# A change to a kernel

A Trainium2 kernel in raw Bass for eight cores. Each change is traced through the code before it is run; then its result is given, and at the end why.

## The inputs

From the reference program:

~~~python
kernel_name = 'mk_flamingo_gated_d4_seqx_r8_3bc8b9'
~~~

The reference program's inputs, by name, type and shape, before any split over the cores:

~~~text
x: float32 [16, 64, 512]
ctx_4096: float32 [16, 64, 512]
mask_1x1xSxS2_ff0: float32 [1, 1, 64, 64]
g_xattn: float32 [4]
g_ffn: float32 [4]
L0_xattn_Wq: float32 [512, 512]
L0_xattn_bq: float32 [512]
L0_xattn_Wk: float32 [512, 512]
L0_xattn_bk: float32 [512]
L0_xattn_Wv: float32 [512, 512]
L0_xattn_bv: float32 [512]
L0_ffn_router_w: float32 [8, 512]
L0_ffn_router_b: float32 [8]
L0_ffn_A: float32 [8, 16, 512]
L0_ffn_Bm: float32 [8, 512, 16]
L1_xattn_Wq: float32 [512, 512]
L1_xattn_Wk: float32 [512, 128]
L1_xattn_Wv: float32 [512, 128]
L1_xattn_Wo: float32 [512, 512]
L1_ffn_W: float32 [512, 512]
L1_ffn_bias: float32 [512]
L1_ffn_A: float32 [16, 16, 512]
L1_ffn_Bf: float32 [16, 512, 16]
L1_ffn_coeffs: float32 [16]
L1_ffn_scales: float32 [16]
L2_xattn_q_proj_w: float32 [4096, 512]
L2_xattn_k_proj_w: float32 [1024, 512]
L2_xattn_v_proj_w: float32 [1024, 512]
L2_xattn_o_proj_w: float32 [512, 4096]
L2_xattn_q_norm_w: float32 [128]
L2_xattn_k_norm_w: float32 [128]
L2_ffn_w_gate: float32 [1376, 512]
L2_ffn_w_up: float32 [1376, 512]
L2_ffn_w_down: float32 [512, 1376]
L3_xattn_Wq: float32 [1536, 512]
L3_xattn_Wk: float32 [384, 512]
L3_xattn_Wv: float32 [384, 512]
L3_xattn_Wo: float32 [512, 1536]
L3_ffn_w_gate_up: float32 [2752, 512]
L3_ffn_w_down: float32 [512, 1376]
~~~

## The kernel

This version passes the check below. Parts that the changes do not touch are left out, as marked.

~~~python
from contextlib import ExitStack
import numpy as np
import concourse.bass as bass
from concourse import mybir
F32 = mybir.dt.float32
F32R = mybir.dt.float32r
ALU = mybir.AluOpType
ACT = mybir.ActivationFunctionType
AX = mybir.AxisListType
CORES = 8
P = 128
B, S, D = 16, 64, 512
TOK = B * S
T = TOK // P
KC = D // P
HALF = TOK // 2
OWN_B = B // CORES
assert OWN_B * S == P and T == CORES
EPS = 1e-5
# ... lines 20 to 22 left out
E_BUFS = 3
F0_E, F0_R, F0_SCALING = 8, 16, 8.0 / 16
F0_N = F0_E + P
L1_KV, L1_REP, L1_HD = 8, 4, 16
F1_ER = 256
FF = 1376
FF_CUTS = [(0, 512), (512, 512), (1024, FF - 1024)]
FF_BLOCKS = -(-FF // P)
REP = 4
L2_KV, L2_HD = 8, 128
L3_KV, L3_HD = 4, 96
L3_KVD = L3_KV * L3_HD
PIECE = 2048
# ... lines 36 to 45 stand in the diff
    down = [(f"d{c}", 2, -(-n // P) * D) for c, (_, n) in enumerate(FF_CUTS)]
    return gate_up + down
FF_PIECES = ff_pieces()
# ... lines 49 to 56 left out
    for layer, groups in ((2, L2_KV), (3, L3_KV)):
# ... lines 58 to 60 left out
    at = queue.index(("ring", "l2q6"))
# ... lines 62 to 82 left out
def carve(region, sizes, at=0):
    parts = {}
    for name, shape in sizes.items():
        n = int(np.prod(shape))
        part = region[:, at:at + n]
        if len(shape) > 1:
            axes = "abcd"[:len(shape)]
            part = part.rearrange(f"p ({' '.join(axes)}) -> p {' '.join(axes)}", **dict(zip(axes, shape)))
        parts[name] = part
        at += n
    return parts, at
class Ring:
    def __init__(self, psum, banks, ready, drained):
        self.psum, self.banks, self.ready, self.drained = psum, banks, ready, drained
        self.at, self.n = {}, 0
    def fill(self, pe, key):
        n, depth = self.n, len(self.banks)
        self.at[key] = n
        self.n += 1
        if n >= depth:
            pe.wait_ge(self.drained[n % depth], n // depth)
        return self.psum[:, self.banks[n % depth], :]
    def filled(self, eng, key):
        n = self.at[key]
        eng.wait_ge(self.ready, n + 1)
        return self.psum[:, self.banks[n % len(self.banks)], :]
    def bank(self, key):
        return self.psum[:, self.banks[self.at[key] % len(self.banks)], :]
    def out(self, key):
        return self.drained[self.at[key] % len(self.banks)]
    def copied(self, eng, key):
        n, depth = self.at[key], len(self.banks)
        eng.wait_ge(self.drained[n % depth], n // depth + 1)
def build(nc, x_d, ctx_d, l0w_d, stream_d, f2_d, params_d, consts_d, out):
# ... lines 117 to 124 left out
    with ExitStack() as top:
        def sb(name, shape, dt=F32, scope=top):
            return scope.enter_context(nc.sbuf_tensor(name, shape, dt))
        def sem(name):
            return top.enter_context(nc.semaphore(name))
        psum = top.enter_context(nc.psum_tensor("psum", [P, 8, 512], F32))
        X = sb("X", [P, D])
        xn = sb("xn", [P, 2, D])
        xT = sb("xT", [P, KC, P])
        ctx_own = sb("ctx_own", [P, KC, P])
# ... lines 135 to 137 left out
        ln_stats = sb("ln_stats", [P, T, 6])
        ln_mv = sb("ln_mv", [P, T, 2])
# ... lines 140 to 145 stand in the diff
        er_w = sb("er_w", [P, 2])
        qk_norm = sb("qk_norm", [P, 1])
# ... lines 148 to 159 left out
        A_COLS, B_COLS = 20 * TOK, 17 * TOK + TOK // 2
        with ExitStack() as s:
            area_a = sb("area_a", [P, A_COLS], F32, s)
# ... lines 163 to 185 left out
        l2_k, l2_v, l2_vs, l2_kr, l2_sq, l2_kss, l2_kms, l2_rk = (m[n] for n in ("l2_k", "l2_v", "l2_vs", "l2_kr", "l2_sq", "l2_kss", "l2_kms", "l2_rk"))
        l1, a1 = carve(area_a, {"k": (2, P), "vt": (P,), "v": (OWN_B, 4, 2 * L1_HD), "q": (L1_REP, P), "d": (4, 2 * L1_REP, S),
                                "pt": (4, L1_REP, P), "o": (L1_REP, P), "gb": (D,),
                                "mx": (4, 8), "sm": (4, 8), "rs": (4, 8)}, a0)
        f0, _ = carve(area_a, {"h": (P,), "logit": (F0_E,), "p": (F0_E,), "m": (1,), "beats": (F0_E, F0_E), "ties": (F0_E, F0_E),
# ... lines 191 to 194 left out
        f1, a1f = carve(area_a, {"at": (2, D)}, a1)
# ... lines 196 to 198 left out
        l2, a5 = carve(area_a, {"q": (L2_KV, REP, P), "qs": (TURN_LAG + 1, REP, L2_HD), "d": (2, REP, S), "pt": (2, 2, P), "o": (2, REP, P), "sq": (REP, L2_HD),
                                "ss": (L2_KV, REP), "rms": (L2_KV, REP), "rq": (L2_KV, REP), "mx": (2, REP), "sm": (2, REP), "rs": (2, REP)}, a0)
# ... lines 201 to 210 stand in the diff
        def const(name):
            at, n = CONST[name]
            return consts[:, at:at + n]
        def param(name):
            at, n = PARAM[name]
            return params[:, at:at + n]
        ident_in, consts_in, params_in, more_params_in, own_in = (sem(n) for n in ("ident_in", "consts_in", "params_in", "more_params_in", "own_in"))
        x_in = [sem(f"x_in{i}") for i in range(2)]
        ctx_in_sem = [sem(f"ctx_in{i}") for i in range(2 * KC)]
        wk_in_sem = [sem(f"wk_in{i}") for i in range(KC)]
        wq_in_sem = [sem(f"wq_in{i}") for i in range(2)]
        ring_in = [sem(f"ring_in{i}") for i in range(SLOTS)]
# ... lines 223 to 228 stand in the diff
        l0_below_ready, l0_f_ready, l0_part_ready, l0_fs_ready, l0_p_ready = (sem(f"l0_{n}") for n in ("below_ready", "f_ready", "part_ready", "fs_ready", "p_ready"))
        pool_chain = sem("pool_chain")
        f0_shifted, f0_exp, f0_hw_ready = sem("f0_shifted"), sem("f0_exp"), sem("f0_hw_ready")
        v_zeroed, zeroed, zeros_read = sem("v_zeroed"), sem("zeroed"), sem("zeros_read")
        l2_k_meaned, l2_rk_ready, l2_ks_ready, qk_ready = (sem(n) for n in ("l2_k_meaned", "l2_rk_ready", "l2_ks_ready", "qk_ready"))
# ... lines 234 to 240 stand in the diff
        dve_chain = sem("dve_chain")
        stored = sem("stored")
        gemm = Ring(psum, (0, 1), sem("gemm_ready"), [sem(f"gemm_drained{i}") for i in range(2)])
        turn = Ring(psum, (4, 5), sem("turn_ready"), [sem(f"turn_drained{i}") for i in range(2)])
        quad = Ring(psum, (2, 3, 6, 7), sem("quad_ready"), [sem(f"quad_drained{i}") for i in range(4)])
# ... lines 246 to 261 left out
        def _(pe):
            ident, ones, swap, pair = (const(n) for n in ("ident", "ones", "swap", "pair"))
            def product(dst, terms, first=True, last=True):
                for n, (lhs, rhs) in enumerate(terms):
                    mm = nc.tensor.matmul(dst, lhs, rhs, start=first and n == 0, stop=last and n == len(terms) - 1)
                return mm
# ... lines 268 to 275 left out
            def keep_warm(dst, n):
                for _ in range(n):
                    mm = nc.tensor.matmul(dst, ident, consts[:, 0:D], start=True, stop=True)
                return mm
            def turn_x(i):
                for half in range(2):
                    dst = turn.fill(pe, ("ln", i, half))
                    if half == 0 and LN_WARM[i]:
                        keep_warm(dst, LN_WARM[i])
                    pe.wait_ge(xn_ready, T + 2 * (i - 1) + half + 1)
                    for kc in range(2):
                        at = (2 * half + kc) * P
                        mm = nc.tensor.transpose(dst[:, kc * P:(kc + 1) * P], xn[:, 0, at:at + P], ident)
                    mm.then_inc(turn.ready, 1)
            def turned(i):
                for half in range(2):
                    turn.copied(pe, ("ln", i, half))
# ... lines 293 to 411 left out
            def l2_rows(ring_, m, half, chunks=range(KC)):
                w = weights(f"l2{m}{half}")
                key = ("l2" + m, half)
                dst = ring_.fill(pe, key) if chunks[0] == 0 else ring_.bank(key)
                mm = product(dst, [(ctx_own[:, kc, :], w[:, kc * D:(kc + 1) * D]) for kc in chunks], chunks[0] == 0, chunks[-1] == KC - 1)
                if chunks[-1] == KC - 1:
                    mm.then_inc(ring_.ready, 1)
                    read_by(f"l2{m}{half}", ring_)
# ... lines 420 to 440 left out
            for i in range(4):
# ... lines 442 to 469 stand in the diff
            for r in range(L1_REP):
# ... lines 471 to 476 stand in the diff
                for kc in range(KC):
                    mm = nc.tensor.transpose(dst[:, kc * P:(kc + 1) * P], w[:, kc * F1_ER + c * P:kc * F1_ER + (c + 1) * P], ident)
                mm.then_inc(gemm.ready, 1)
            def f1_merge(kc, parts=range(3)):
                ab, w = weights("f1ab"), weights("f1w")
                for c in range(2):
                    gemm.copied(pe, ("f1at", c))
                key = ("f1w", kc)
                dst = quad.fill(pe, key) if parts[0] == 0 else quad.bank(key)
                terms = [(f1["at"][:, c, kc * P:(kc + 1) * P], ab[:, KC * F1_ER + c * D:KC * F1_ER + (c + 1) * D]) for c in range(2)]
                terms.append((ident, w[:, kc * D:(kc + 1) * D]))
                mm = product(dst, [terms[i] for i in parts], parts[0] == 0, parts[-1] == 2)
                if parts[-1] == 2:
                    mm.then_inc(quad.ready, 1)
# ... lines 491 to 516 left out
            f1_merge(2, range(0, 1))
            l1_turn(2)
# ... lines 519 to 525 stand in the diff
                    tok = slice(b * S, (b + 1) * S)
                    mm = nc.tensor.matmul(dst[32 * g:32 * g + 32, :].rearrange("p (r n) -> p r n", r=L1_REP)[:, :, tok], l1["v"][:, b, g, :],
# ... lines 528 to 531 left out
            dst = gemm.fill(pe, "l1y")
# ... lines 533 to 548 stand in the diff
                product(dst[:, 0:n_q], [(xT[:, kc, :], w[:, kc * n_q:(kc + 1) * n_q]) for kc in range(KC)]).then_inc(quad.ready, 1)
# ... lines 550 to 554 left out
                    mm = nc.tensor.transpose(dst[0:hd, h * P:(h + 1) * P], a["qs"][:, j % a["qs"].shape[1], h, :], ident)
# ... lines 556 to 601 left out
            def l2_attention():
# ... lines 603 to 619 left out
                outputs(2, l2, L2_KV - 2, L2_HD, L2_KV, l2_o_read, range(0, 2))
                l2_values(L2_KV - 1)
# ... lines 622 to 627 stand in the diff
            l2_attention()
            def feed_forward(layer):
                split = layer == 2
# ... lines 631 to 636 left out
                def done(name, ring_):
                    if not split:
                        read_by(f"f3{name}", ring_)
                def gate_up(c):
# ... lines 641 to 649 stand in the diff
                        done(f"{m}{c}", quad)
# ... lines 651 to 659 left out
                def down(c):
# ... lines 661 to 665 left out
                    last = c == len(FF_CUTS) - 1
# ... lines 667 to 678 left out
                down(0)
# ... lines 680 to 690 stand in the diff
                for j in range(L3_KV):
                    mm = nc.tensor.transpose(dst[0:L3_HD, j * P:(j + 1) * P], l3["kt"][:, s, j * L3_HD:(j + 1) * L3_HD], ident)
# ... lines 693 to 705 left out
            def l3_values(j):
# ... lines 707 to 711 left out
                for b in range(OWN_B):
                    tok = slice(b * S, (b + 1) * S)
                    mm = nc.tensor.matmul(dst[0:L3_HD, :, tok], l3["v"][:, b, j * L3_HD:(j + 1) * L3_HD], l3["pt"][:, j % 2, :, tok], start=True, stop=True)
# ... lines 715 to 725 stand in the diff
            group_queries(3, 0, REP * L3_HD)
            l3_turn_keys(1)
# ... lines 728 to 735 stand in the diff
            l3_scores(0)
# ... lines 737 to 805 left out
        def _(pool):
# ... lines 807 to 811 left out
            def root(i, at, n=1):
                pool.wait_ge(var_ready, i + 1)
                nc.gpsimd.tensor_tensor(ln_rstd[:, at:at + n], ln_ve[:, at:at + n], minus_half[:, 0:n], ALU.pow).then_inc(rstd_ready, 1)
# ... lines 815 to 822 left out
            def link(ins):
                nonlocal adds
                adds += 1
                ins.then_inc(pool_chain, 1)
                pool.wait_ge(pool_chain, adds)
# ... lines 828 to 843 left out
            nc.gpsimd.memset(l1["v"], 0.0).then_inc(v_zeroed, 1)
            l0_total(2)
            def l2_key_norm(half):
                (gemm, quad)[half].copied(pool, ("l2k", half))
                nc.gpsimd.tensor_scalar(l2_kms[:, half, :], l2_kss[:, half, :], 1.0 / L2_HD, EPS, ALU.mult, ALU.add).then_inc(l2_k_meaned, 1)
                pool.wait_ge(l2_k_meaned, half + 1)
                nc.gpsimd.tensor_tensor(l2_rk[:, half, :], l2_kms[:, half, :], minus_half[:, :], ALU.pow).then_inc(l2_rk_ready, 1)
# ... lines 851 to 873 stand in the diff
            def copy(dst, src, function=ACT.Copy, **kw):
                return nc.scalar.activation(dst, src, function, **kw)
            def evacuate(ring_, key, dst, src, function=ACT.Copy, **kw):
                copy(dst, src, function, **kw).then_inc(ring_.out(key), 1)
            def by_chunk(ap):
                return ap.rearrange("p (k n) -> p k n", n=P)
            def ln_half(i, half):
                return by_chunk(turn.filled(act, ("ln", i, half))[:, 0:D // 2])
# ... lines 882 to 982 left out
            def l2_keys(half):
                key = ("l2k", half)
                ring_ = (gemm, quad)[half]
                src = ring_.filled(act, key)
                if half:
                    gemm.copied(act, ("l2k", 0))
                for j in range(4):
                    copy(l2_sq[:, j, :], src[:, j * L2_HD:(j + 1) * L2_HD], ACT.Square, accum_out=l2_kss[:, half, j:j + 1])
                evacuate(ring_, key, l2_kr[:, half, :], src)
            def l2_rows(ring_, key, dst, half):
                evacuate(ring_, key, dst[:, 4 * half:4 * half + 4, :].rearrange("p j d -> p (j d)"), ring_.filled(act, key))
# ... lines 994 to 996 left out
            def turned(i):
                for half in range(2):
# ... lines 999 to 1026 stand in the diff
                evacuate(gemm, ("f1at", c), f1["at"][:, c, :], gemm.filled(act, ("f1at", c)), scale=er_w[:, c:c + 1])
            def f1_merged(kc):
                evacuate(quad, ("f1w", kc), f1["w"][:, kc, :], quad.filled(act, ("f1w", kc)))
# ... lines 1030 to 1036 stand in the diff
            f1_turned(1)
            l1_exps(0)
# ... lines 1039 to 1052 left out
            def f2_ternary(i):
                _, _, at, n, _ = f2_at[FF_PIECES[i][0]]
                act.wait_ge(rounded, i + 1)
                copy(f2_t[:, at:at + n], f2_w[:, at:at + n], bias=-MAGIC).then_inc(f2_ready, 1)
# ... lines 1057 to 1074 left out
            def l2_squares(j):
# ... lines 1076 to 1078 left out
                for h in range(REP):
                    ins = copy(l2["sq"][:, h, :], src[:, h * L2_HD:(h + 1) * L2_HD], ACT.Square, accum_out=l2["ss"][:, j, h:h + 1])
# ... lines 1081 to 1085 left out
            def l2_attention():
                for i in range(L2_KV + L2_LAG + 2):
# ... lines 1088 to 1092 left out
                        turned_queries(2, l2, i - TURN_LAG, L2_HD)
                    if L2_LAG + 1 <= i <= L2_KV + L2_LAG:
# ... lines 1095 to 1108 stand in the diff
                return [(P, at // P, whole)] + ([(n % P, at // P + whole, 1)] if n % P else [])
            def feed_forward(layer):
                by_act, other, function = ("u", "g", ACT.Copy) if layer == 2 else ("g", "u", ACT.Silu)
                def half_product(c):
                    n = FF_CUTS[c][1]
                    key = (by_act, layer, c)
# ... lines 1115 to 1121 stand in the diff
                    for rows, at, n in blocks(c):
                        first = (at - FF_CUTS[c][0] // P) * P
                        ins = copy(dst[0:rows, at:at + n, :], src[0:rows, first:first + n * P].rearrange("p (a n) -> p a n", a=n))
                    ins.then_inc(f2_h_hi if layer == 2 else turn.out(("h", layer, c)), 1)
                half_product(0)
                half_product(1)
                hidden(0)
# ... lines 1129 to 1159 stand in the diff
            l3_rows(1)
            turned_queries(3, l3, 1, L3_HD)
# ... lines 1162 to 1179 left out
        def _(dve):
            V = nc.vector
            steps = 0
            def mark(ins):
                nonlocal steps
                steps += 1
                ins.then_inc(dve_chain, 1)
            def settle():
                dve.wait_ge(dve_chain, steps)
            def link(ins):
                mark(ins)
                settle()
            def stats(x, t=0):
                link(V.bn_stats(ln_stats[:, t, :], x))
                link(V.bn_aggr(ln_mv[:, t, :], ln_stats[:, t, :]))
                return V.tensor_scalar(ln_ve[:, t:t + 1], ln_mv[:, t, 1:2], EPS, None, ALU.add)
            def inverse(i):
# ... lines 1197 to 1212 stand in the diff
                    toks = slice(half * HALF, (half + 1) * HALF)
                    dve.wait_ge(ctx_hi_done, 2 * kc + half + 1)
                    V.tensor_tensor(ctx_lo[:, kc, toks], ctx_in[:, kc, toks], ctx_hi[:, kc, toks], ALU.subtract).then_inc(ctx_ready, 1)
            def l0_stats(t):
                if t % 4 == 0:
                    dve.wait_ge(x_in[t // 4], (2 - t // 4) * 16)
                ins = stats(tile_rows(t), t)
                if t % 2:
                    ins.then_inc(var_ready, 1)
# ... lines 1222 to 1301 left out
            V.tensor_tensor(l0_fs[:, :, :], l0_f[:, :, :], l0_part[:, :, :], ALU.mult).then_inc(l0_fs_ready, 1)
            e = l0_own[:, 0:4 * (HT - 1), :].rearrange("p (g r) q -> p g r q", r=4)
            mark(V.tensor_tensor(e, e, l0_f[:, :, :].unsqueeze(2).to_broadcast([P, HT - 1, 4, S]), ALU.mult))
            V.tensor_reduce(out=l0_red[:, :], in_=quad.filled(dve, "l0sum").rearrange("p (n q) -> p q n", n=8), axis=AX.X, op=ALU.add).then_inc(quad.out("l0sum"), 1)
            quad.copied(dve, "l0sum")
            link(V.reciprocal(l0_rs[:, :], l0_red[:, :]))
            dve.wait_ge(l0_exp, PAIRS - 2 + 4)
# ... lines 1309 to 1319 stand in the diff
            dve.wait_ge(f0_exp, 1)
# ... lines 1321 to 1327 left out
            link(V.tensor_reduce(out=f0["rank"], in_=f0["beats"], axis=AX.X, op=ALU.add))
# ... lines 1329 to 1339 stand in the diff
                V.tensor_tensor(d, src, mx.unsqueeze(2).to_broadcast([P, n, keys]), ALU.subtract).then_inc(ring_.out(key), 1)
            def softmax_back(d, sm, rs, n, keys, ready):
                link(V.tensor_reduce(out=sm, in_=d, axis=AX.X, op=ALU.add))
                link(V.reciprocal(rs, sm))
                V.tensor_tensor(d, d, rs.unsqueeze(2).to_broadcast([P, n, keys]), ALU.mult).then_inc(ready, 1)
# ... lines 1345 to 1347 left out
            def l1_back(g):
                dve.wait_ge(l1_exp, g + 1)
                if g < 3:
                    link(V.tensor_reduce(out=l1["sm"][:, g, :], in_=l1["d"][:, g, :, :], axis=AX.X, op=ALU.add))
                    V.reciprocal(l1["rs"][:, g, :], l1["sm"][:, g, :]).then_inc(l1_rs_ready, 1)
# ... lines 1353 to 1359 left out
            l1_front(3)
# ... lines 1361 to 1372 stand in the diff
            def f2_scales():
                V.tensor_scalar(w_scale[:, :], turn.filled(dve, "abs")[:, 0:3], 1.0 / (FF * D), None, ALU.mult).then_inc(turn.out("abs"), 1)
# ... lines 1375 to 1380 left out
            def f2_round(i):
                _, m, at, n, _ = f2_at[FF_PIECES[i][0]]
                w = f2_w[:, at:at + n]
                link(V.tensor_scalar(w, w, w_inv[:, m:m + 1], MAGIC, ALU.mult, ALU.add))
                V.tensor_scalar(w, w, MAGIC - 1.0, MAGIC + 1.0, ALU.max, ALU.min).then_inc(rounded, 1)
            def l2_queries(j):
# ... lines 1387 to 1393 stand in the diff
                src = quad.filled(dve, key)[:, 0:REP * S].rearrange("p (h k) -> p h k", h=REP)
                V.tensor_tensor(d, src, param("mask").unsqueeze(1).to_broadcast([P, REP, S]), ALU.add).then_inc(quad.out(key), 1)
                quad.copied(dve, key)
                link(V.tensor_reduce(out=mx, in_=d, axis=AX.X, op=ALU.max))
                V.tensor_tensor(d, d, mx.unsqueeze(2).to_broadcast([P, REP, S]), ALU.subtract).then_inc(l2_shifted, 1)
# ... lines 1399 to 1401 left out
            def l2_attention():
                for i in range(L2_KV + L2_LAG):
# ... lines 1404 to 1407 left out
                    if i == 0:
# ... lines 1409 to 1418 stand in the diff
                V.tensor_copy(l3["qs"][:, j % 2, :, :], src).then_inc(quad.out(key), 1)
# ... lines 1420 to 1424 left out
            def feed_forward(layer):
                by_act, other = ("u", "g") if layer == 2 else ("g", "u")
                def hidden(c):
# ... lines 1428 to 1434 stand in the diff
                    key = ("h", layer, c)
                    src = turn.filled(dve, key)
                    dve.wait_ge(f2_h_hi, c + 1)
                    for i in range(-(-n // P)):
                        rows, blk = min(P, n - i * P), at // P + i
                        ins = V.tensor_tensor(ff["lo"][0:rows, blk, :], src[0:rows, i * P:(i + 1) * P], ff["hi"][0:rows, blk, :], ALU.subtract)
                    ins.then_inc(turn.out(key), 1)
# ... lines 1442 to 1446 left out
                if layer == 2:
# ... lines 1448 to 1454 stand in the diff
                src = turn.filled(dve, key)[:, 0:D // 2].rearrange("p (k n) -> p k n", n=P)
# ... lines 1456 to 1462 stand in the diff
            l3_queries(2)
# ... lines 1464 to 1468 left out
            l3_front(2)
# ... lines 1470 to 1476 stand in the diff
def cols(m):
# ... lines 1478 to 1485 left out
    for c, (at, n) in enumerate(FF_CUTS):
# ... lines 1487 to 1530 left out
        at, n = PARAM[name]
# ... lines 1532 to 1538 left out
        at, n = CONST[name]
        consts[:, at:at + n] = a
    maps = []
    for core in range(CORES):
# ... lines 1543 to 1552 left out
    ins = [nc.dram_tensor(n, a.shape, mybir.dt.from_np(a.dtype), kind="ExternalInput").ap() for n, a in maps[0].items()]
# ... lines 1554 to 1557 left out
~~~

## The check

Each version is built for the chip and then run in the instruction-level simulator with its race detector on. The run must end, and the outputs must be finite and agree with the reference within bounds. A version can fail by a data race, a semaphore race, a deadlock, NaN or inf, wrong values, a read of memory that it has not written, or a refusal by the build. The simulator fills memory that was never written with NaN and refuses most reads of bytes that still belong to an earlier tile.

## Change 1, to the kernel above

~~~diff
--- before.py
+++ after.py
@@ -36,10 +36,9 @@
 RING, RING_MORE = 4, 2
 SLOTS = RING + RING_MORE
 START_WARM = 4
-LN_WARM = {1: 0, 2: 0, 3: 0, 4: 0, 5: 0, 6: 0, 7: 4}
+LN_WARM = {1: 0, 2: 0, 3: 0, 4: 0, 5: 0, 6: 0, 7: 1}
 L2_LAG = 5
 TURN_LAG = 2
-F2_WARM = 1
 MAGIC = 1.5 * 2.0 ** 23
 def ff_pieces():
     gate_up = [(f"{m}{c}", i, KC * n) for c, (_, n) in enumerate(FF_CUTS) for i, m in enumerate("gu")]
@@ -140,6 +139,8 @@
         ln_ve = sb("ln_ve", [P, T])
         ln_rstd = sb("ln_rstd", [P, T])
         minus_half = sb("minus_half", [P, REP])
+        ln_sum = sb("ln_sum", [P, T])
+        ln_by = sb("ln_by", [P, T])
         warm = sb("warm", [P, 16])
         tanh_g = sb("tanh_g", [P, 8])
         gate = sb("gate", [P, 4])
@@ -201,10 +202,10 @@
         ff, a2 = carve(area_a, {"e": (2, D), "h": (3, D), "t": (FF_BLOCKS, P)}, a0)
         m, a3 = carve(area_ar, {"hi": (FF_BLOCKS, P), "lo": (FF_BLOCKS, P), "x_hi": (KC, P), "x_lo": (KC, P)}, a2)
         ff.update(m)
-        l3, a4 = carve(area_a, {"k": (L3_KV, OWN_B, 2, S), "v": (OWN_B, L3_KVD), "xs": (KC, P),
+        l3, a4 = carve(area_a, {"k": (L3_KV, OWN_B, 2, S), "v": (OWN_B, L3_KVD),
                                 "qs": (2, REP, L3_HD), "q": (L3_KV, REP, P), "d": (2, REP, P), "pt": (2, REP, P), "o": (2, REP, P),
                                 "mx": (2, REP), "sm": (2, REP), "rs": (2, REP)}, a0)
-        m, a9 = carve(area_a, {"kt": (2, L3_KVD)}, 14 * TOK)
+        m, a9 = carve(area_a, {"kt": (2, L3_KVD), "cs": (KC, P)}, 14 * TOK)
         l3.update(m)
         assert max(a3, a4, a5) <= 14 * TOK and a9 <= 16 * TOK
         f2_w, f2_t = area_b, area_br
@@ -223,6 +224,7 @@
         f2_in = [sem(f"f2_in{i}") for i in range(len(FF_PIECES))]
         wk_hi_done, wq_hi_done, ctx_hi_done = sem("wk_hi_done"), sem("wq_hi_done"), sem("ctx_hi_done")
         wk_ready, wq_ready, ctx_ready = sem("wk_ready"), sem("wq_ready"), sem("ctx_ready")
+        ln_by_ready = sem("ln_by_ready")
         exponent_ready, var_ready, rstd_ready, xn_ready, x_hi_done = (sem(n) for n in ("exponent_ready", "var_ready", "rstd_ready", "xn_ready", "x_hi_done"))
         tanh_ready, er_ready = sem("tanh_ready"), sem("er_ready")
         l0_first_ready, l0_m_ready, mx_ready, l0_exp, l0_added, l0_own_ready = (sem(n) for n in ("l0_first_ready", "l0_m_ready", "mx_ready", "l0_exp", "l0_added", "l0_own_ready"))
@@ -234,7 +236,7 @@
         l1_exp, l1_rs_ready, l1_p_ready, l1_p_last = (sem(n) for n in ("l1_exp", "l1_rs_ready", "l1_p_ready", "l1_p_last"))
         l2_vs_in, f1_gb_ready = sem("l2_vs_in"), sem("f1_gb_ready")
         l2_squared, l2_meaned, l2_rq_ready, l2_shifted, l2_exp, l2_p_ready, l2_o_read = (sem(f"l2_{n}") for n in ("squared", "meaned", "rq_ready", "shifted", "exp", "p_ready", "o_read"))
-        l3_xs_ready, l3_exp, l3_p_ready, l3_o_read = (sem(f"l3_{n}") for n in ("xs_ready", "exp", "p_ready", "o_read"))
+        l3_cs_ready, l3_exp, l3_p_ready, l3_o_read = (sem(f"l3_{n}") for n in ("cs_ready", "exp", "p_ready", "o_read"))
         abs_ready, abs_row_ready, w_scaled = sem("abs_ready"), sem("abs_row_ready"), sem("w_scaled")
         rounded, f2_ready = sem("rounded"), sem("f2_ready")
         f2_x_hi, f2_h_hi, ff_d_read = sem("f2_x_hi"), sem("f2_h_hi"), sem("ff_d_read")
@@ -442,28 +444,30 @@
                 y = dst.rearrange("p (d h) -> p h d", h=L0_H)[:, 4 * i:4 * i + 4, :]
                 mm = nc.tensor.transpose(y, l0_out[:, i * P:(i + 1) * P], ident)
             mm.then_inc(turn.ready, 1)
-            l2_rows(gemm, "k", 0, range(1, KC))
-            dst = gemm.fill(pe, "l1vs")
+            l2_rows(gemm, "k", 0, range(1, 2))
+            dst = quad.fill(pe, "l1vs")
             gemm.copied(pe, "l1kv")
-            nc.tensor.matmul(dst[:, 0:P], swap, l1["vt"], start=True, stop=True).then_inc(gemm.ready, 1)
-            l2_rows(quad, "k", 1, range(0, 1))
+            nc.tensor.matmul(dst[:, 0:P], swap, l1["vt"], start=True, stop=True).then_inc(quad.ready, 1)
             turn_x(1)
+            l2_rows(gemm, "k", 0, range(2, 3))
             w = weights("f0")
-            dst = gemm.fill(pe, "f0h")
+            dst = quad.fill(pe, "f0h")
             turned(1)
-            product(dst[:, 0:F0_N], [(xT[:, kc, :], w[:, kc * F0_N:(kc + 1) * F0_N]) for kc in range(KC)]).then_inc(gemm.ready, 1)
-            l2_rows(quad, "k", 1, range(1, KC))
-            l2_rows(quad, "v", 0, range(0, 1))
+            product(dst[:, 0:F0_N], [(xT[:, kc, :], w[:, kc * F0_N:(kc + 1) * F0_N]) for kc in range(KC)]).then_inc(quad.ready, 1)
+            l2_rows(gemm, "k", 0, range(3, KC))
+            l2_rows(quad, "k", 1, range(0, 3))
             dst = turn.fill(pe, "f0t")
             pe.wait_ge(f0_hw_ready, 1)
             nc.tensor.transpose(dst[:, 0:P], f0["hw"], ident).then_inc(turn.ready, 1)
+            l2_rows(quad, "k", 1, range(3, KC))
             w = weights("f0")
             dst = gemm.fill(pe, "f0y")
             turn.copied(pe, "f0t")
             nc.tensor.matmul(dst, f0["t"], w[:, KC * F0_N:KC * F0_N + D], start=True, stop=True).then_inc(gemm.ready, 1)
             read_by("f0", gemm)
-            l2_rows(quad, "v", 0, range(1, KC))
+            l2_rows(quad, "v", 0, range(0, 2))
             turn_x(2)
+            l2_rows(quad, "v", 0, range(2, 3))
             w = weights("l1q")
             dst = gemm.fill(pe, "l1q")
             turned(2)
@@ -471,6 +475,7 @@
                 mm = product(dst[:, r * P:(r + 1) * P], [(w[:, kc * D + r * P:kc * D + (r + 1) * P], xT[:, kc, :]) for kc in range(KC)])
             mm.then_inc(gemm.ready, 1)
             read_by("l1q", gemm)
+            l2_rows(quad, "v", 0, range(3, KC))
             def f1_turn(c):
                 w = weights("f1ab")
                 dst = gemm.fill(pe, ("f1at", c))
@@ -519,7 +524,7 @@
             l1_turn(3)
             f1_merge(2, range(1, 2))
             dst = gemm.fill(pe, "l1o")
-            gemm.copied(pe, "l1vs")
+            quad.copied(pe, "l1vs")
             for g in range(4):
                 turn.copied(pe, ("l1t", g))
                 for b in range(OWN_B):
@@ -533,16 +538,18 @@
             gemm.copied(pe, "l1o")
             product(dst, [(l1["o"][:, r, :], w[:, r * D:(r + 1) * D]) for r in range(L1_REP)]).then_inc(gemm.ready, 1)
             read_by("l1o", gemm)
-            f1_merge(3)
+            f1_merge(3, range(0, 2))
+            turn_x(3)
+            f1_merge(3, range(2, 3))
             read_by("f1ab", quad)
             read_by("f1w", quad)
-            turn_x(3)
             dst = gemm.fill(pe, "f1y")
             turned(3)
             for kc in range(KC):
                 quad.copied(pe, ("f1w", kc))
-            product(dst, [(xT[:, kc, :], f1["w"][:, kc, :]) for kc in range(KC)]).then_inc(gemm.ready, 1)
-            l2_rows(gemm, "v", 1)
+                mm = product(dst, [(xT[:, kc, :], f1["w"][:, kc, :])], kc == 0, kc == KC - 1)
+            mm.then_inc(gemm.ready, 1)
+            l2_rows(gemm, "v", 1, range(0, 2))
             def group_queries(layer, j, n_q):
                 w = weights(f"l{layer}q{j}")
                 dst = quad.fill(pe, ("q", layer, j))
@@ -622,6 +629,7 @@
                 outputs(2, l2, L2_KV - 2, L2_HD, L2_KV, l2_o_read, range(2, REP))
                 outputs(2, l2, L2_KV - 1, L2_HD, L2_KV, l2_o_read)
             turn_x(4)
+            l2_rows(gemm, "v", 1, range(2, KC))
             l2_turn_keys(0)
             l2_turn_keys(1)
             turned(4)
@@ -641,9 +649,6 @@
                     n = FF_CUTS[c][1]
                     for m in "gu":
                         dst = quad.fill(pe, (m, layer, c))
-                        if split and m == "g" and c == 0:
-                            keep_warm(dst, F2_WARM)
-                            turned(5)
                         w = matrix(f"{m}{c}")
                         xs = (ff["x_hi"], ff["x_lo"]) if split else (xT,)
                         product(dst[:, 0:n], [(x[:, kc, :], w[:, kc * n:(kc + 1) * n]) for kc in range(KC) for x in xs]).then_inc(quad.ready, 1)
@@ -680,11 +685,14 @@
                 turn_h(2)
                 down(1)
                 down(2)
-            def l3_product(m, s, x):
-                dst = quad.fill(pe, ("l3" + m, s))
+            def l3_product(m, s, x, chunks=range(KC)):
+                key, first, last = ("l3" + m, s), chunks[0] == 0, chunks[-1] == KC - 1
+                dst = quad.fill(pe, key) if first else quad.bank(key)
                 w2 = [weights(f"l3kv{i}") for i in range(2)]
                 at = "kv".index(m)
-                product(dst[:, 0:L3_KVD], [(x[:, kc, :], w2[kc // 2][:, (kc % 2 * 2 + at) * L3_KVD:(kc % 2 * 2 + at + 1) * L3_KVD]) for kc in range(KC)]).then_inc(quad.ready, 1)
+                mm = product(dst[:, 0:L3_KVD], [(x[:, kc, :], w2[kc // 2][:, (kc % 2 * 2 + at) * L3_KVD:(kc % 2 * 2 + at + 1) * L3_KVD]) for kc in chunks], first, last)
+                if last:
+                    mm.then_inc(quad.ready, 1)
             def l3_turn_keys(s):
                 dst = turn.fill(pe, ("l3kt", s))
                 quad.copied(pe, ("l3k", s))
@@ -715,11 +723,15 @@
                 mm.then_inc(quad.ready, 1)
             def l3_outputs(j, heads=range(REP)):
                 outputs(3, l3, j, L3_HD, L3_KV, l3_o_read, heads)
-            l3_product("k", 0, ctx_own)
+            l3_product("k", 0, ctx_own, range(0, 2))
             turn_x(5)
+            l3_product("k", 0, ctx_own, range(2, KC))
+            turned(5)
             feed_forward(2)
-            l3_product("v", 0, ctx_own)
+            pe.wait_ge(l3_cs_ready, 2)
+            l3_product("v", 0, l3["cs"], range(0, 2))
             turn_x(6)
+            l3_product("v", 0, l3["cs"], range(2, KC))
             l3_turn_keys(0)
             turned(6)
             l3_product("k", 1, xT)
@@ -728,8 +740,7 @@
             group_queries(3, 1, REP * L3_HD)
             turn_queries(3, l3, 0, L3_HD)
             group_queries(3, 2, REP * L3_HD)
-            pe.wait_ge(l3_xs_ready, 2)
-            l3_product("v", 1, l3["xs"])
+            l3_product("v", 1, xT)
             for i in range(2):
                 read_by(f"l3kv{i}", quad)
             turn_queries(3, l3, 1, L3_HD)
@@ -851,23 +862,40 @@
                 pool.wait_ge(l2_rk_ready, half + 1)
                 k = l2_kr[:, half, :].rearrange("p (j d) -> p j d", j=4)
                 nc.gpsimd.tensor_tensor(k, k, l2_rk[:, half, :].unsqueeze(2).to_broadcast([P, 4, L2_HD]), ALU.mult).then_inc(l2_ks_ready, 1)
-            root(T // 2, 0)
+            def root_by(i, factor, other=1.0):
+                at = slice(i, i + 1)
+                pool.wait_ge(rstd_ready, T // 2 + i)
+                nc.gpsimd.tensor_scalar(ln_by[:, at], ln_rstd[:, at], factor, other, ALU.mult, ALU.mult).then_inc(ln_by_ready, 1)
+            root(T // 2, 1)
             l2_key_norm(0)
             l2_key_norm(1)
-            root(T // 2 + 1, 0)
+            root(T // 2 + 1, 2)
+            root_by(2, L1_HD ** -0.5)
             for g in range(3):
                 d, rs = l1["d"][:, g, :, :], l1["rs"][:, g, :]
                 pool.wait_ge(l1_rs_ready, g + 1)
                 nc.gpsimd.tensor_tensor(d, d, rs.unsqueeze(2).to_broadcast([P, 8, S]), ALU.mult).then_inc(l1_p_ready, 1)
-            root(T // 2 + 2, 0)
-            root(T // 2 + 3, 0)
+            root(T // 2 + 2, 3)
+            pool.wait_ge(tanh_ready, 1)
+            root_by(3, tanh_g[:, 5:6])
+            pool.wait_ge(abs_ready, len(FF_PIECES))
+            pool.wait_ge(own_in, 16)
+            for half in range(2):
+                here, there = slice(half * S, (half + 1) * S), slice((1 - half) * S, (2 - half) * S)
+                nc.gpsimd.tensor_copy(l3["cs"][:, :, here], ctx_own[:, :, there]).then_inc(l3_cs_ready, 1)
+            root(T // 2 + 3, 4)
+            root_by(4, ln_rstd[:, 4:5], 1.0 / L2_HD)
+            pool.wait_ge(ln_by_ready, 3)
             for j in range(L2_KV):
                 pool.wait_ge(l2_squared, j + 1)
-                nc.gpsimd.tensor_scalar(l2["rms"][:, j, :], l2["ss"][:, j, :], 1.0 / L2_HD, EPS, ALU.mult, ALU.add).then_inc(l2_meaned, 1)
+                nc.gpsimd.tensor_scalar(l2["rms"][:, j, :], l2["ss"][:, j, :], ln_by[:, 4:5], EPS, ALU.mult, ALU.add).then_inc(l2_meaned, 1)
                 pool.wait_ge(l2_meaned, j + 1)
                 nc.gpsimd.tensor_tensor(l2["rq"][:, j, :], l2["rms"][:, j, :], minus_half[:, :], ALU.pow).then_inc(l2_rq_ready, 1)
-            for i in range(4, 7):
-                root(T // 2 + i, 0)
+            root(T // 2 + 4, 5)
+            root_by(5, ln_rstd[:, 5:6])
+            root(T // 2 + 5, 6)
+            root_by(6, L3_HD ** -0.5)
+            root(T // 2 + 6, 7)
         @block.scalar
         def _(act):
             loads = 0
@@ -999,28 +1027,28 @@
                     evacuate(turn, ("ln", i, half), xT[:, 2 * half:2 * half + 2, :], ln_half(i, half))
             def l1_values():
                 act.wait_ge(v_zeroed, 1)
-                src = gemm.filled(act, "l1vs")
+                src = quad.filled(act, "l1vs")
                 gemm.copied(act, "l1kv")
                 for b in range(OWN_B):
                     for i in range(2):
                         part = slice(i * S, (i + 1) * S)
                         rows = (l1["vt"] if i == b else src[:, 0:P])[part, :].rearrange("p (g i d) -> p g i d", g=4, i=2)[:, :, i, :]
                         ins = copy(l1["v"][part, b, :, i * L1_HD:(i + 1) * L1_HD], rows)
-                ins.then_inc(gemm.out("l1vs"), 1)
+                ins.then_inc(quad.out("l1vs"), 1)
             for b in range(2):
                 src = quad.filled(act, ("l0o", b))[:, 0:4 * S].rearrange("p (i q) -> p i q", i=4)
                 evacuate(quad, ("l0o", b), l0_out.rearrange("p (i b q) -> p i b q", i=4, b=2)[:, :, b, :], src)
-            l2_keys(0)
             turned(1)
-            l1_values()
             act.wait_ge(f0_shifted, 1)
             copy(f0["p"], f0["p"], ACT.Exp).then_inc(f0_exp, 1)
+            l2_keys(0)
+            l1_values()
+            evacuate(turn, "f0t", f0["t"], turn.filled(act, "f0t")[:, 0:P])
             l2_keys(1)
-            evacuate(turn, "f0t", f0["t"], turn.filled(act, "f0t")[:, 0:P])
-            l2_rows(quad, ("l2v", 0), l2_v, 0)
             turned(2)
             f2_abs("l1q")
             evacuate(gemm, "l1q", l1["q"].rearrange("p r n -> p (r n)"), gemm.filled(act, "l1q"))
+            l2_rows(quad, ("l2v", 0), l2_v, 0)
             def f1_turned(c):
                 if c == 0:
                     act.wait_ge(er_ready, 1)
@@ -1030,7 +1058,8 @@
             def l1_exps(g):
                 quad.copied(act, ("l1s", g))
                 d = l1["d"][:, g, :, :]
-                copy(d, d, ACT.Exp, scale=L1_HD ** -0.5).then_inc(l1_exp, 1)
+                act.wait_ge(ln_by_ready, 1)
+                copy(d, d, ACT.Exp, scale=ln_by[:, 2:3]).then_inc(l1_exp, 1)
             def l1_turned(g):
                 evacuate(turn, ("l1t", g), l1["pt"][:, g, :, :].rearrange("p r n -> p (r n)"), turn.filled(act, ("l1t", g)))
             f1_turned(0)
@@ -1095,14 +1124,15 @@
                         turned_weights(2, l2, i - L2_LAG - 1)
                     if L2_LAG <= i < L2_KV + L2_LAG:
                         l2_exps(i - L2_LAG)
-                    if 1 <= i <= L2_LAG:
+                    if 1 <= i <= L2_LAG - 1:
                         f2_ternary(i - 1)
-                    if L2_KV < i <= L2_KV + 4:
-                        f2_ternary(L2_LAG + i - L2_KV - 1)
+                    if L2_KV < i <= L2_KV + 5:
+                        f2_ternary(L2_LAG + i - L2_KV - 2)
             def l3_exps(j):
                 d = l3["d"][:, j % 2, :, :]
                 quad.copied(act, ("s", 3, j))
-                copy(d, d, ACT.Exp, scale=L3_HD ** -0.5).then_inc(l3_exp, 1)
+                act.wait_ge(ln_by_ready, 5)
+                copy(d, d, ACT.Exp, scale=ln_by[:, 6:7]).then_inc(l3_exp, 1)
             def blocks(c):
                 at, n = FF_CUTS[c]
                 whole = n // P
@@ -1115,7 +1145,11 @@
                     src = quad.filled(act, key)
                     if c >= 2:
                         quad.copied(act, (other, layer, c - 2))
-                    evacuate(quad, key, ff["e"][:, c % 2, 0:n], src[:, 0:n], function)
+                    scale = {}
+                    if layer == 3:
+                        act.wait_ge(rstd_ready, T // 2 + 7)
+                        scale = {"scale": ln_rstd[:, 7:8]}
+                    evacuate(quad, key, ff["e"][:, c % 2, 0:n], src[:, 0:n], function, **scale)
                 def hidden(c):
                     src = turn.filled(act, ("h", layer, c))
                     dst = ff["hi"] if layer == 2 else ff["t"]
@@ -1129,31 +1163,29 @@
                 half_product(2)
                 hidden(1)
                 hidden(2)
+            def l3_scale(s, rows=slice(0, P)):
+                if s == 0:
+                    return {}
+                act.wait_ge(rstd_ready, T // 2 + 6)
+                return {"scale": ln_rstd[rows, 6:7]}
             def l3_keys(s):
-                evacuate(quad, ("l3k", s), l3["kt"][:, s, :], quad.filled(act, ("l3k", s))[:, 0:L3_KVD])
+                evacuate(quad, ("l3k", s), l3["kt"][:, s, :], quad.filled(act, ("l3k", s))[:, 0:L3_KVD], **l3_scale(s))
             def l3_rows(s):
                 src = quad.filled(act, ("l3v", s))
-                copy(l3["v"][0:S, s, :], src[0:S, 0:L3_KVD])
-                evacuate(quad, ("l3v", s), l3["v"][S:P, 1 - s, :], src[S:P, 0:L3_KVD])
+                copy(l3["v"][0:S, 1 - s, :], src[0:S, 0:L3_KVD], **l3_scale(s, slice(0, S)))
+                evacuate(quad, ("l3v", s), l3["v"][S:P, s, :], src[S:P, 0:L3_KVD], **l3_scale(s, slice(S, P)))
             def l3_turned_keys(s):
                 src = turn.filled(act, ("l3kt", s))[0:L3_HD, :].rearrange("p (j b k) -> p j b k", j=L3_KV, b=2)
-                copy(l3["k"][0:L3_HD, :, 0, s, :], src[:, :, 0, :])
-                evacuate(turn, ("l3kt", s), l3["k"][0:L3_HD, :, 1, 1 - s, :], src[:, :, 1, :])
+                copy(l3["k"][0:L3_HD, :, 0, 1 - s, :], src[:, :, 0, :])
+                evacuate(turn, ("l3kt", s), l3["k"][0:L3_HD, :, 1, s, :], src[:, :, 1, :])
             l2_attention()
             l3_keys(0)
             for half in range(2):
                 copy(ff["x_hi"][:, 2 * half:2 * half + 2, :], ln_half(5, half)).then_inc(f2_x_hi, 1)
             feed_forward(2)
+            turned(6)
+            l3_turned_keys(0)
             l3_rows(0)
-            for half in range(2):
-                src, chunks = ln_half(6, half), slice(2 * half, 2 * half + 2)
-                evacuate(turn, ("ln", 6, half), xT[:, chunks, :], src)
-            l3_turned_keys(0)
-            for half in range(2):
-                src, chunks = xT[:, 2 * half:2 * half + 2, :], slice(2 * half, 2 * half + 2)
-                turn.copied(act, ("ln", 6, half))
-                copy(l3["xs"][:, chunks, 0:S], src[:, :, S:P])
-                copy(l3["xs"][:, chunks, S:P], src[:, :, 0:S]).then_inc(l3_xs_ready, 1)
             l3_keys(1)
             l3_turned_keys(1)
             turned_queries(3, l3, 0, L3_HD)
@@ -1197,16 +1229,17 @@
                 dve.wait_ge(rstd_ready, i + 1)
             def normalise(x, slot, t=0):
                 V.tensor_scalar(xn[:, slot, :], x, ln_mv[:, t, 0:1], ln_rstd[:, t:t + 1], ALU.subtract, ALU.mult).then_inc(xn_ready, 1)
+            def add_to_x(ring_, key, g, i=None):
+                src = ring_.filled(dve, key)
+                total = {} if i is None else {"accum_out": ln_sum[:, i:i + 1]}
+                V.scalar_tensor_tensor(out=X[:, :], in0=src, scalar=g, in1=X[:, :], op0=ALU.mult, op1=ALU.add, **total).then_inc(ring_.out(key), 1)
+                ring_.copied(dve, key)
             def layer_norm(i):
-                stats(X[:, :]).then_inc(var_ready, 1)
-                inverse(T // 2 + i - 1)
                 for half in range(2):
                     cols = slice(half * D // 2, (half + 1) * D // 2)
-                    V.tensor_scalar(xn[:, 0, cols], X[:, cols], ln_mv[:, 0, 0:1], ln_rstd[:, 0:1], ALU.subtract, ALU.mult).then_inc(xn_ready, 1)
-            def add_to_x(ring_, key, g):
-                src = ring_.filled(dve, key)
-                V.scalar_tensor_tensor(out=X[:, :], in0=src, scalar=g, in1=X[:, :], op0=ALU.mult, op1=ALU.add).then_inc(ring_.out(key), 1)
-                ring_.copied(dve, key)
+                    V.scalar_tensor_tensor(out=xn[:, 0, cols], in0=ln_sum[:, i:i + 1].to_broadcast([P, D // 2]), scalar=-1.0 / D, in1=X[:, cols],
+                                           op0=ALU.mult, op1=ALU.add).then_inc(xn_ready, 1)
+                stats(X[:, :], i).then_inc(var_ready, 1)
             V.memset(xn[:, 0, :], 0.0).then_inc(zeroed, 1)
             for kc in range(KC):
                 for half in range(2):
@@ -1309,11 +1342,12 @@
             last = (PAIRS - 2) % E_BUFS
             for h, n, e in ((0, 8, l0_own[:, 0:8, :]), (8, 4, l0_own[:, 8:12, :]), (12, 4, l0_e[:, last:last + 2, :, 0, :].rearrange("p b r q -> p (b r) q"))):
                 V.tensor_tensor(l0_own[:, h:h + n, :], e, l0_rs[:, :].unsqueeze(1).to_broadcast([P, n, S]), ALU.mult).then_inc(l0_p_ready, 1)
-            add_to_x(turn, "l0y", tanh_g[:, 0:1])
+            add_to_x(turn, "l0y", tanh_g[:, 0:1], 1)
             layer_norm(1)
-            src = gemm.filled(dve, "f0h")
-            mark(V.tensor_tensor(f0["logit"], src[:, 0:F0_E], param("router_b"), ALU.add))
-            V.tensor_copy(f0["h"], src[:, F0_E:F0_N]).then_inc(gemm.out("f0h"), 1)
+            src = quad.filled(dve, "f0h")
+            inverse(T // 2)
+            mark(V.scalar_tensor_tensor(out=f0["logit"], in0=src[:, 0:F0_E], scalar=ln_rstd[:, 1:2], in1=param("router_b"), op0=ALU.mult, op1=ALU.add))
+            V.tensor_copy(f0["h"], src[:, F0_E:F0_N]).then_inc(quad.out("f0h"), 1)
             settle()
             link(V.tensor_reduce(out=f0["m"], in_=f0["logit"], axis=AX.X, op=ALU.max))
             V.tensor_scalar(f0["p"], f0["logit"], f0["m"], None, ALU.subtract).then_inc(f0_shifted, 1)
@@ -1329,11 +1363,11 @@
             link(V.scalar_tensor_tensor(out=f0["w"], in0=f0["rank"], scalar=1.5, in1=f0["p"], op0=ALU.is_lt, op1=ALU.mult))
             link(V.tensor_reduce(out=f0["m"], in_=f0["w"], axis=AX.X, op=ALU.add))
             link(V.reciprocal(f0["m"], f0["m"]))
-            link(V.tensor_scalar(f0["w"], f0["w"], f0["m"], None, ALU.mult))
-            gemm.copied(dve, "f0h")
+            link(V.tensor_scalar(f0["w"], f0["w"], f0["m"], ln_rstd[:, 1:2], ALU.mult, ALU.mult))
+            quad.copied(dve, "f0h")
             V.tensor_tensor(f0["hw"].rearrange("p (e r) -> p e r", e=F0_E), f0["h"].rearrange("p (e r) -> p e r", e=F0_E),
                             f0["w"].unsqueeze(2).to_broadcast([P, F0_E, F0_R]), ALU.mult).then_inc(f0_hw_ready, 1)
-            add_to_x(gemm, "f0y", gate[:, 0:1])
+            add_to_x(gemm, "f0y", gate[:, 0:1], 2)
             layer_norm(2)
             def softmax_front(ring_, key, src, d, mx, n, keys):
                 link(V.tensor_reduce(out=mx, in_=src, axis=AX.X, op=ALU.max))
@@ -1361,12 +1395,13 @@
             l1_back(2)
             l1_back(3)
             V.tensor_scalar(l1["gb"], param("f1_bias"), tanh_g[:, 5:6], None, ALU.mult).then_inc(f1_gb_ready, 1)
-            add_to_x(gemm, "l1y", tanh_g[:, 1:2])
+            add_to_x(gemm, "l1y", tanh_g[:, 1:2], 3)
             layer_norm(3)
             dve.wait_ge(f1_gb_ready, 1)
             dve.wait_ge(xn_ready, T + 6)
             link(V.tensor_tensor(X[:, :], X[:, :], l1["gb"], ALU.add))
-            add_to_x(gemm, "f1y", tanh_g[:, 5:6])
+            dve.wait_ge(ln_by_ready, 2)
+            add_to_x(gemm, "f1y", ln_by[:, 3:4], 4)
             layer_norm(4)
             dve.wait_ge(abs_ready, len(FF_PIECES))
             V.tensor_reduce(out=abs_row[:, :], in_=abs_part[:, :, :], axis=AX.X, op=ALU.add).then_inc(abs_row_ready, 1)
@@ -1387,7 +1422,8 @@
                 key = ("q", 2, j)
                 src = quad.filled(dve, key).rearrange("p (h d) -> p h d", h=REP)
                 dve.wait_ge(l2_rq_ready, j + 1)
-                V.tensor_tensor(l2["qs"][:, j % (TURN_LAG + 1), :, :], src, l2["rq"][:, j, :].unsqueeze(2).to_broadcast([P, REP, L2_HD]), ALU.mult).then_inc(quad.out(key), 1)
+                V.scalar_tensor_tensor(out=l2["qs"][:, j % (TURN_LAG + 1), :, :], in0=src, scalar=ln_rstd[:, 4:5],
+                                       in1=l2["rq"][:, j, :].unsqueeze(2).to_broadcast([P, REP, L2_HD]), op0=ALU.mult, op1=ALU.mult).then_inc(quad.out(key), 1)
             def l2_front(j):
                 key = ("s", 2, j)
                 d, mx = l2["d"][:, j % 2, :, :], l2["mx"][:, j % 2, :]
@@ -1409,10 +1445,10 @@
                         f2_scales()
                     if i >= L2_LAG:
                         back(l2, i - L2_LAG, S, l2_exp, l2_p_ready)
-                    if i < L2_LAG:
+                    if i < L2_LAG - 1:
                         f2_round(i)
-                    if L2_KV <= i < L2_KV + 4:
-                        f2_round(L2_LAG + i - L2_KV)
+                    if L2_KV <= i < L2_KV + 5:
+                        f2_round(L2_LAG + i - L2_KV - 1)
             def l3_queries(j):
                 key = ("q", 3, j)
                 src = quad.filled(dve, key)[:, 0:REP * L3_HD].rearrange("p (h d) -> p h d", h=REP)
@@ -1428,7 +1464,12 @@
                     n = FF_CUTS[c][1]
                     key = (other, layer, c)
                     quad.copied(dve, (by_act, layer, c))
-                    ins = V.tensor_tensor(ff["h"][:, c, 0:n], quad.filled(dve, key)[:, 0:n], ff["e"][:, c % 2, 0:n], ALU.mult)
+                    u = quad.filled(dve, key)[:, 0:n]
+                    if layer == 2:
+                        ins = V.tensor_tensor(ff["h"][:, c, 0:n], u, ff["e"][:, c % 2, 0:n], ALU.mult)
+                    else:
+                        inverse(T // 2 + 6)
+                        ins = V.scalar_tensor_tensor(out=ff["h"][:, c, 0:n], in0=u, scalar=ln_rstd[:, 7:8], in1=ff["e"][:, c % 2, 0:n], op0=ALU.mult, op1=ALU.mult)
                     ins.then_inc(quad.out(key), 1)
                 def low(c):
                     at, n = FF_CUTS[c]
@@ -1448,7 +1489,7 @@
                     low(1)
                     low(2)
             l2_attention()
-            add_to_x(gemm, "l2y", tanh_g[:, 2:3])
+            add_to_x(gemm, "l2y", tanh_g[:, 2:3], 5)
             layer_norm(5)
             for half in range(2):
                 key, chunks = ("ln", 5, half), slice(2 * half, 2 * half + 2)
@@ -1456,7 +1497,9 @@
                 dve.wait_ge(f2_x_hi, half + 1)
                 V.tensor_tensor(ff["x_lo"][:, chunks, :], src, ff["x_hi"][:, chunks, :], ALU.subtract).then_inc(turn.out(key), 1)
             feed_forward(2)
-            add_to_x(gemm, ("fy", 2), gate[:, 3:4])
+            dve.wait_ge(ln_by_ready, 4)
+            link(V.tensor_tensor(gate[:, 3:4], gate[:, 3:4], ln_by[:, 5:6], ALU.mult))
+            add_to_x(gemm, ("fy", 2), gate[:, 3:4], 6)
             layer_norm(6)
             l3_queries(0)
             l3_queries(1)
@@ -1470,7 +1513,7 @@
             l3_back(2)
             l3_front(3)
             l3_back(3)
-            add_to_x(gemm, "l3y", tanh_g[:, 3:4])
+            add_to_x(gemm, "l3y", tanh_g[:, 3:4], 7)
             layer_norm(7)
             feed_forward(3)
             add_to_x(gemm, ("fy", 3), tanh_g[:, 7:8])
~~~

### Trace

**Step 1. Inventory, in diff order.**
- Constants: `LN_WARM[7]` 4→1, `F2_WARM` gone.
- New `ln_sum`, `ln_by`, each [P, 8]. `l3["xs"]` is dropped and `cs` (KC, P) is carved after `kt`. Semaphore `ln_by_ready` is added and `l3_xs_ready` becomes `l3_cs_ready`.
- PE: `l1vs` and `f0h` move from gemm to quad. The l2 k0, k1, v0, v1 products, `f1_merge(3)` and the l3 k0 and v0 products are split by chunk. `turn_x(3)` moves up. `turned(5)` is placed before the feed forward. l3 v0 uses `cs`, v1 uses `xT`.
- Pool: `root` writes column i; `root_by` is new; `cs` copies are new; rms uses `ln_by[:,4:5]`.
- ACT: reordered evacuations, AP scales for exps and Silu, l3 slot swap, later ternaries.
- DVE: `add_to_x` gains `accum_out`; `layer_norm` only subtracts the mean; rstd is applied later; `f2_round` shifts.

**Step 2. Carves.** `kt` is 2·384 = 768 columns and `cs` 4·128 = 512, so from 14336 the end is 15616, below 16·1024 = 16384. New l3 offsets from a0: k 0-1024, v 1024-1792, qs 1792-2560, q 2560-4608, d 4608-5632. ff holds e 0-1024, h 1024-2560, t 2560-3968, hi 3968-5376. Could an l3 write hit live ff data? ACT writes `k` only after `turned(6)`, which follows DVE's `add_to_x` of `("fy", 2)`, which follows all ff products. The reverse direction goes through `l3y` and `layer_norm(7)`. Both are ordered. SBUF growth is 64 bytes per partition.

**Step 3. Variance counts.** Layer 0 gives `var_ready` 4; `layer_norm(i)` makes it 4+i. `root(T//2+i-1, i)` waits 4+i and makes `rstd_ready` 4+i. `root_by(i)` waits 4+i. First: i=1, values 5 and 5, and DVE `inverse(T//2)` waits 5. Middle: i=4 gives 8. Last: i=7 gives 11, matching ACT's `T // 2 + 7` and `inverse(T // 2 + 6)`. `ln_by_ready` runs 1 (i=2), 2 (3), 3 (4), 4 (5), 5 (6); the waits are 1, 2, 3, 4, 5 in the matching places.

**Step 4. Deferred rstd algebra.**
- f0: logit = src·rstd + b; LoRA weights get rstd through the second pointer scalar, both fp32.
- l1: max subtraction, then exp with rstd·16^-0.5; a positive scale commutes with max.
- f1: `ln_by[:,3:4]` = rstd·tanh. The bias goes in through `gb` before the add, so `ln_sum[4]` includes it.
- l2: rms = ss·rstd²/128 + EPS, then qs = q·rstd·rq. Exact.
- FF layer 2: `by_act` is Copy, so g·u carries rstd²; `root_by(5, ln_rstd[:, 5:6])` is rstd², and `gate[:, 3:4]` is multiplied with a `link`.
- l3: k and v of x are scaled at evacuation with matching rows; the query rstd sits in `ln_by[:,6:7]`.
- FF layer 3: Silu(rstd·g)·(rstd·u).
Nothing is missing or applied twice.

**Step 5. Mean.** `accum_out` writes sum(X) into `ln_sum[:, i]`; `ring_.copied(dve, key)` waits before the next read. xn = sum·(-1/512) + X. Both SBUF inputs start at partition 0. The Trainium skill describes an accumulator output as two instructions; the increment hangs on the builder's call, and the printed lines do not show its order. X is not written until `stats` has linked its reads.

**Step 6. Ring order.** `ready` counts fills, so fills and completions must keep one order. gemm: l2k0, f0y, l1q, f1at0, f1at1, l1o, l1y, f1y, l2v1. No gemm fill falls between the pieces of l2k0 or of l2v1. quad: l1vs, f0h, l2k1, l2v0, then the l1 scores; l2k1's gap holds only a turn fill, l2v0's gap turn and gemm. All `copied`/`out` uses of l1vs and f0h change to quad, including the one before `l1o`.

**Step 7. Deadlock around f0?** PE sends f0h, then l2k0's last chunk. ACT does `turned(1)`, waits `f0_shifted`, exps, then l2_keys(0), l1_values, f0t. DVE needs only f0h, root 1 and the exp. Pool gives root 1 before waiting on l2k0. PE reaches f0t after l2k1's first three chunks, and the last chunk follows before ACT asks for it. l1q's fill needs l2k0 drained, which ACT does before. The four l1 scores need l1vs, f0h, l2k1, l2v0 drained, all earlier on ACT. It does not close into a cycle.

**Step 8. l2v1 and turn_x(3).** l2v1's second part follows `turn_x(4)`; ACT's place for it is left out, but either order against `turned(4)` works, since PE waits on neither between them. `f1_merge(3)` likewise completes before PE waits `turned(3)`.

**Step 9. Swap of slots.** Batch 0 keys: ctx (s=0) in slot 1, x in slot 0. Batch 1: ctx slot 0, x slot 1. Values from `cs`: rows 0:64 are batch 1 ctx into v[0:S, 1], rows 64:128 batch 0 ctx into v[S:P, 0]. Values from `xT`: v[0:S, 0] and v[S:P, 1]. Each matches its key slot. Whether `l3_front` applies an order-dependent mask is in left-out lines.

**Step 10. `cs` writes.** Pool waits `abs_ready` for all nine pieces and `own_in` 16, then writes 15104-15616 while l2 is still to come. Is another tensor alive there? The carve of `l2_kr` and its kin is left out; the assert keeps 14-16·TOK apart from l2, ff and l3. PE waits `l3_cs_ready` 2. DVE reaches its own `abs_ready` wait with nothing needed from Pool after `root_by(3)`, so this wait makes no cycle.

**Step 11. l3 product order.** ACT: `l3_keys(0)`, x_hi, ff, `turned(6)`, keys, rows. PE's l3kt0 fill needs ln(6,0) drained, which `turned(6)` gives first. `turned(5)` waits DVE's x_lo increments, posted before `feed_forward`.

**Step 12. Rounding.** DVE: i=0..3 rounds 0..3, then i=8..12 gives 5+8-8-1 = 4 up to 8. ACT: i=1..4 gives 0..3, i=9..13 gives 4..8. Nine pieces each; the loops reach 12 and 14. ACT i=12 exps serve DVE's back(7) before round 8.

**Step 13. Weighing.** No fault is shown. The riskiest new access is Pool's early `cs` write, guarded by the `abs_ready` wait and the `a9 <= 16 * TOK` assert; next is `accum_out`, closed by `ring_.copied`. The forecast is a pass, with the left-out carves as the remaining doubt.

Verdict before the run: it passes the check (chance of passing: 77 in 100).

### Result

The version passed the check. It also gave the right result on a Trainium2 chip.

## Why change 1 passed

A near version failed with a data race:

~~~text
PsumBankConflict: PSUM bank conflict (core 0): Activation READ(psum) and the earlier PE WRITE(psum) both use PSUM bank 1, partitions 0-31, and nothing orders them: the earlier instruction is PE instruction #552 and engine Activation is only synchronized with PE instructions through #551.
Prior Instruction I-775 :  PE Matmult wait:S[ring_in2]>=16 out=[dt.float32@psum_set+512:[[4096, 128], [1, 512]]] in=[dt.float32@ring_set+5632:[[8192, 128], [1, 512]], dt.float32@ctx_own_set+384:[[512, 128], [1, 128]]] start_tensor_calc=False stop_tensor_calc=True tile_size=(128, 128) tile_position=(0, 0)  update:S[gemm_ready]++1
[cut]
~~~

From that version to this one:

~~~diff
--- before.py
+++ after.py
@@ -446,7 +446,7 @@
             mm.then_inc(turn.ready, 1)
             l2_rows(gemm, "k", 0, range(1, 2))
-            dst = gemm.fill(pe, "l1vs")
+            dst = quad.fill(pe, "l1vs")
             gemm.copied(pe, "l1kv")
-            nc.tensor.matmul(dst[:, 0:P], swap, l1["vt"], start=True, stop=True).then_inc(gemm.ready, 1)
+            nc.tensor.matmul(dst[:, 0:P], swap, l1["vt"], start=True, stop=True).then_inc(quad.ready, 1)
             turn_x(1)
             l2_rows(gemm, "k", 0, range(2, 3))
@@ -525,5 +525,5 @@
             f1_merge(2, range(1, 2))
             dst = gemm.fill(pe, "l1o")
-            gemm.copied(pe, "l1vs")
+            quad.copied(pe, "l1vs")
             for g in range(4):
                 turn.copied(pe, ("l1t", g))
@@ -1028,5 +1028,5 @@
             def l1_values():
                 act.wait_ge(v_zeroed, 1)
-                src = gemm.filled(act, "l1vs")
+                src = quad.filled(act, "l1vs")
                 gemm.copied(act, "l1kv")
                 for b in range(OWN_B):
@@ -1035,5 +1035,5 @@
                         rows = (l1["vt"] if i == b else src[:, 0:P])[part, :].rearrange("p (g i d) -> p g i d", g=4, i=2)[:, :, i, :]
                         ins = copy(l1["v"][part, b, :, i * L1_HD:(i + 1) * L1_HD], rows)
-                ins.then_inc(gemm.out("l1vs"), 1)
+                ins.then_inc(quad.out("l1vs"), 1)
             for b in range(2):
                 src = quad.filled(act, ("l0o", b))[:, 0:4 * S].rearrange("p (i q) -> p i q", i=4)
~~~

The place most easily broken is the gemm ring while `("l2k", 0)` is computed in pieces. `filled` waits on one counter for the whole ring, `eng.wait_ge(self.ready, n + 1)`, so increments must come in the order of the fills. This rule comes from the code.

The near version kept `dst = gemm.fill(pe, "l1vs")` after the piece `range(1, 2)`, with `.then_inc(gemm.ready, 1)` on the swap matmul. That increment came before the last piece of the older fill. It met the wait of `l2_keys(0)`, `src = ring_.filled(act, key)`, one fill early.

The message fits. PE #552 writes bank 1, reads `ctx_own_set+384` (chunk 3), has `start_tensor_calc=False` and `stop_tensor_calc=True`, and itself updates `gemm_ready`. Activation was synchronized only through #551. The Activation read is likely the one in `l2_keys(0)`; the message does not name it.

Here `dst = quad.fill(pe, "l1vs")` and `.then_inc(quad.ready, 1)` put the swap product on the other ring. Between the printed pieces of `("l2k", 0)` nothing else increments `gemm.ready`, since `f0h` is on quad too. On quad, `l1vs`, `f0h`, `("l2k", 1)` and `("l2v", 0)` finish in fill order. PE's `quad.copied(pe, "l1vs")` and ACT's `quad.filled` and `quad.out` follow the move.

The trace in hindsight. The forecast was right. Step 6 decided it: it states that fills and completions must keep one order and finds no gemm fill between the pieces. Step 13 nevertheless ranked the `cs` write and `accum_out` above this risk.

Step 7 is false in "all earlier on ACT": `f0h` is drained on DVE, by `V.tensor_copy(f0["h"], src[:, F0_E:F0_N]).then_inc(quad.out("f0h"), 1)`. The no-cycle finding survives.

Piece 0 of `("l2k", 0)`, the l1 score fills (steps 6 and 7), the second half of l2v1 on ACT (step 8), a mask in `l3_front` (step 9) and the carves (step 10) rest on left-out lines. For the inputs run, the result bears out the values in steps 5 and 9; the detector reported no conflict at `cs`.

To carry over. When an accumulation is split into pieces on a ring with one `ready` counter, check that no later fill of the same ring increments that counter before the last piece does.
